# A change to a kernel

A Trainium2 kernel in raw Bass. Each change is traced through the code before it is run; then its result is given, and at the end why.

## The inputs

From the reference program:

~~~python
kernel_name = 'mk_gps_d2_gnn_r32_ae08c1'
~~~

The reference program's inputs, by name, type and shape:

~~~text
x: float32 [3125, 256]
src: int32 [50000]
dst: int32 [50000]
L0_gnn_theta_w: float32 [256, 256]
L0_gnn_theta_b: float32 [256]
L0_gnn_phi_w: float32 [256, 256]
L0_gnn_phi_b: float32 [256]
L0_mix_w_qkv: float32 [256, 768]
L0_mix_b_qkv: float32 [768]
L0_mix_norm_g: float32 [256]
L0_mix_norm_b: float32 [256]
L0_mix_w_fc1: float32 [256, 768]
L0_mix_b_fc1: float32 [768]
L0_mix_w_fc2: float32 [768, 256]
L0_mix_b_fc2: float32 [256]
L0_ffn_Wr: float32 [256, 8]
L0_ffn_br: float32 [8]
L0_ffn_W1: float32 [8, 256, 256]
L0_ffn_b1: float32 [8, 256]
L0_ffn_g1: float32 [8, 256]
L0_ffn_be1: float32 [8, 256]
L0_ffn_m1: float32 [8, 256]
L0_ffn_v1: float32 [8, 256]
L0_ffn_W2: float32 [8, 256, 256]
L0_ffn_b2: float32 [8, 256]
L0_ffn_g2: float32 [8, 256]
L0_ffn_be2: float32 [8, 256]
L0_ffn_m2: float32 [8, 256]
L0_ffn_v2: float32 [8, 256]
L0_ffn_Wo: float32 [8, 256, 256]
L0_ffn_bo: float32 [8, 256]
L1_gnn_W1l: float32 [256, 256]
L1_gnn_b1l: float32 [256]
L1_gnn_W1r: float32 [256, 256]
L1_gnn_W2l: float32 [256, 256]
L1_gnn_b2l: float32 [256]
L1_gnn_W2r: float32 [256, 256]
L1_gnn_W3l: float32 [256, 256]
L1_gnn_b3l: float32 [256]
L1_gnn_W3r: float32 [256, 256]
L1_mix_t: float32 [4]
L1_mix_w_qkv: float32 [256, 384]
L1_mix_mem_kv: float32 [2, 4, 32, 4]
L1_mix_w_out: float32 [128, 256]
L1_mix_b_out: float32 [256]
L1_mix_g_out: float32 [256]
L1_mix_g_pre: float32 [256]
L1_ffn_attention_mask: float32 [8, 1, 1, 128]
L1_ffn_wr: float32 [256, 1]
L1_ffn_br: float32 [1]
L1_ffn_w1: float32 [256, 1024]
L1_ffn_b1: float32 [1024]
L1_ffn_w2: float32 [1024, 256]
L1_ffn_b2: float32 [256]
~~~

## The kernel

This version passes the check below. Parts that the changes do not touch are left out, as marked.

~~~python
from contextlib import ExitStack
import concourse.bass as bass
from concourse import mybir
F32 = mybir.dt.float32
F16 = mybir.dt.float16
BF16 = mybir.dt.bfloat16
I32 = mybir.dt.int32
ALU = mybir.AluOpType
ACT = mybir.ActivationFunctionType
AX = mybir.AxisListType
N = 3125
E = 50000
D = 256
P = 128
KH = D // P
B = 125
NB = N // B
T = 448
NT = -(-N // T)
NP = NT * T
EC = E // B
WS = 64.0
W = NP + P
FOLD = 512.0
SPARE = -(-E // W)
WC = 4
WE = WC * B
L = E // B
RING, WB = 2 * NB, 10
NONE = B
HALVES = (slice(0, 112), slice(112, B))
# ... lines 32 to 34 left out
NEXP = 8
HID1 = 4 * D
WP, PB = 8, 4
SG = 5
EDGED = 10
LATE = 3 * NT * NEXP
TOPK = int(0.5 * N) - 1
BIG = 3.3895313892515355e38
ROUND = 12582912.0
ROW = 2 * D + 1
DIGITS = [(28, 7)] + [(s, 15) for s in range(24, -1, -4)]
class Steps:
    def __init__(self, eng, sem):
        self.eng, self.sem, self.base, self.n = eng, sem, 0, 0
    def __call__(self, ins):
        self.n += 1
        ins.then_inc(self.sem, 1)
        self.eng.wait_ge(self.sem, self.base + self.n)
    def turn(self, t, per_turn):
        self.base, self.n = t * per_turn, 0
class Scope(ExitStack):
    def __init__(self, nc, stage):
        super().__init__()
        self.nc, self.stage, self.sems = nc, stage, []
    def sb(self, name, shape, dt=F32):
        return self.enter_context(self.nc.sbuf_tensor(f"{self.stage}_{name}", shape, dt))
    def sem(self, name):
        self.sems.append(self.nc.alloc_semaphore(f"{self.stage}_{name}"))
        return self.sems[-1]
    def __exit__(self, *error):
        if self.sems and not error[0]:
            self.nc.clear_and_free_semaphores(self.sems)
            self.nc.all_engine_barrier()
        return super().__exit__(*error)
class Part(ExitStack):
    def __init__(self, nc, scope, stage):
        super().__init__()
        self.nc, self.scope, self.stage = nc, scope, stage
    def sb(self, name, shape, dt=F32):
        return self.enter_context(self.nc.sbuf_tensor(f"{self.stage}_{name}", shape, dt))
    def sem(self, name):
        return self.scope.sem(f"{self.stage}_{name}")
# ... lines 77 to 86 left out
            def _(pool):
                nc.gpsimd.iota(row_i[:], [[1, P]], base=0, channel_multiplier=0).then_inc(made, 1)
                nc.gpsimd.iota(col_i[:], [[0, 1]], base=0, channel_multiplier=1).then_inc(made, 1)
                nc.gpsimd.iota(spare[:], [[1, L]], base=N * W, channel_multiplier=L).then_inc(made, 1)
# ... lines 91 to 107 left out
def cols(t, width=T):
    return bass.ds(t * width, width)
def half(h):
    return slice(h * P, (h + 1) * P)
def edges(nc, c, src, dst, x, xT, dram, w, loads):
    assert (N + SPARE) * W < 1 << 24 and L == EC and E == B * L and L % WB == 0 and RING % WB == 0 and RING == 2 * NB
    M1 = HID0 // P
    NBAT, BATS = L // WB, RING // WB
    HOT = 16
    NH = EC // HOT
# ... lines 118 to 120 left out
    SCANS = 60
    AT = [SCANS + 48 * t + 7 * k // 2 for t in range(NT) for k in range(14)]
    COUNTS = L - LATE
    scans_by = lambda g: 3 * max(g - 4, 0) if g < 13 else 27 + 2 * (g - 13)
    counts_by = lambda k: (k - SCANS) * COUNTS // (L - SCANS)
    with Scope(nc, "edge") as s:
# ... lines 127 to 145 left out
        with ExitStack() as early:
            sb = lambda name, shape, dt=F32: early.enter_context(nc.sbuf_tensor(f"early_{name}", shape, dt))
# ... lines 148 to 153 left out
        with ExitStack() as late:
            sb = lambda name, shape, dt=F32: late.enter_context(nc.sbuf_tensor(f"mix0_{name}", shape, dt))
            q, sx, cen, hn = (sb(n, [P, KH, T]) for n in ("q", "sx", "cen", "hn"))
            sd = sb("sd", [P, T])
            hid = sb("hid", [P, M1, T])
        with ExitStack() as late:
            sb = lambda name, shape, dt=F32: late.enter_context(nc.sbuf_tensor(f"cells_{name}", shape, dt))
# ... lines 161 to 166 left out
        ps = c.ps
# ... lines 168 to 187 left out
        PE_N, ACT_N, DVE_N = 7 + M1, 3 + M1, 14
        runs = dram.runs[0:E, :].rearrange("(p k) f -> p k f", k=L)
        at = lambda t: slice(t * T, (t + 1) * T)
# ... lines 191 to 193 left out
        with nc.Block() as block:
            @block.sync
            def _(sp):
                with nc.allow_non_contiguous_dma(reason="ends of runs, blocks of 128 rows of weights"):
# ... lines 198 to 218 left out
                    sp.wait_ge(no_carry, 1)
                    sp.dma_start(dram.runs[E:E + 1, :], c.carry[NONE:NONE + 1, :]).then_inc(side_stored, 16)
                    sp.wait_ge(z_ready, 1)
                    for n in range(NBAT):
# ... lines 223 to 225 left out
                        if n == 8:
                            sp.wait_ge(rdo, 1)
                            sp.dma_start(dram.rdeg[0:N].rearrange("(a p) -> a p", p=B), rdeg_t[:]).then_inc(side_stored, 16)
                            sp.dma_start(dram.rdeg[N:NP].rearrange("(o p) -> o p", o=1), c.ones[0:1, 0:NP - N]).then_inc(side_stored, 16)
                            sp.wait_ge(part_out, 1)
                            sp.dma_start(dram.carry.rearrange("(a p) -> a p", p=B), carry_t[:]).then_inc(side_stored, 16)
                        if n == NBAT - 4:
                            sp.wait_ge(side_stored, 64)
                            sp.wait_ge(mixed, (NT - 1) * DVE_N + 5)
                            sp.dma_start(c.carry_rows, dram.carry.partition_broadcast(NONE + 1)).then_inc(rows_in, 16)
                        j = n - 10
                        if 0 <= j < NB:
# ... lines 238 to 261 left out
            def _(pe):
                mm = nc.tensor.matmul
                def turn(g, n):
                    pe.wait_ge(xn_ready, 4 * g + n)
                    for h in range(KH):
                        if g >= 2:
                            pe.wait_ge(taken, KH * (g - 2) + h + 1)
                        for i in range(n):
                            ins = nc.tensor.transpose(ps[KH * (g % 2) + h][:, B * i:B * (i + 1)], xn[:, 4 * g + i, half(h)], c.ident[0:B, 0:B])
                        ins.then_inc(turned, 1)
                def b_rows(j):
                    pe.wait_ge(taken, KH * (j // 4) + KH)
                    if j >= 3:
                        pe.wait_ge(b_out, j - 2)
                    for k in range(KH):
                        ins = mm(ps[b_bank(j)][0:B, 0:D], c.yn[:, k, B * j:B * (j + 1)], wb[:, k, :], start=(k == 0), stop=(k == KH - 1))
                    ins.then_inc(b_done, 1)
                def grams(j):
                    for h in range(KH):
                        mm(ps[4 + h][:, h * P:D], xn[:, j, half(h)], xn[:, j, h * P:D], start=(j == 0), stop=(j == NB - 1))
                        ins = mm(ps[h][:, 0:1], xn[:, j, half(h)], c.ones[0:B, 0:1], start=(j == 0), stop=(j == NB - 1))
                    ins.then_inc(xn_free, 1)
                def degrees(j):
                    pe.wait_ge(hot_ready, j + 1)
                    for k in range(HOT):
                        e = j * HOT + k
                        ins = mm(ps[7][0:B, 0:NB], oh_lo[:, j % 2, k, :], oh_hi[:, e, :], start=(e == 0), stop=(e == EC - 1))
                    ins.then_inc(hot_used, 1)
                for k in range(30):
                    mm(ps[6][:, 0:P], c.ident[:], c.ones[:], start=True, stop=True)
                for g, n in groups:
                    turn(g, n)
                    if g == 1:
                        pe.wait_ge(wb_ready, 1)
                    if g >= 1:
                        for j in range(4 * g - 4, 4 * g):
                            b_rows(j)
                b_rows(NB - 1)
                pe.wait_ge(b_out, NB)
                for j in range(NB):
                    grams(j)
                    if j % 2:
                        degrees(j // 2)
                for j in range(NB // 2, NB):
                    degrees(j)
                pe.wait_ge(deg_ready, 1)
                mm(ps[7][0:B, 0:NB], c.upto[0:B, 0:B], deg[:], start=True, stop=True)
                mm(ps[7][0:B, P:P + NB], c.ones[0:B, 0:B], deg[:], start=True, stop=True).then_inc(cum, 1)
                pe.wait_ge(gram_out, 1)
                nc.tensor.transpose(ps[6][:, D:D + P], gram[:, 0, P:D], c.ident[:])
# ... lines 312 to 314 left out
                pe.wait_ge(rd, 1)
                nc.tensor.transpose(ps[7][0:NB, 2 * P:2 * P + B], rdeg[:], c.ident[0:B, 0:B]).then_inc(rdt, 1)
                pe.wait_ge(rst_ready, 1)
                mm(ps[3][:, D:D + B], c.ones[0:1, :], rst_row[0:1, 0, :], start=True, stop=True).then_inc(rst_done, 1)
                pe.wait_ge(w.loaded, w.total)
                pe.wait_ge(gram_out, 2)
# ... lines 321 to 324 left out
                for k in range(KH):
                    mm(ps[2][0:1, 0:D], gram[:, k, D:D + 1], w.qkv[:, k, 2 * D:3 * D], start=(k == 0), stop=False)
                mm(ps[2][0:1, 0:D], cnt[0:1, 0:1], w.bqkv_row[0:1, 2 * D:3 * D], start=False, stop=True).then_inc(att_pe, 1)
                pe.wait_ge(part_ready, 1)
                nc.tensor.transpose(ps[7][0:NB, 3 * P:3 * P + B], part[:, 0], c.ident[0:B, 0:B]).then_inc(part_turned, 1)
                pe.wait_ge(att_v, 1)
                for h in range(KH):
# ... lines 332 to 339 left out
                def piece(t, k):
# ... lines 341 to 357 left out
                    elif k == 3:
                        pe_wait(mixed, DVE_N, 5)
                        product(nc, ps[6][:, 0:T], [c.mean_w[:]] * KH, [sx[:, i, :] for i in range(KH)]).then_inc(pe_done, 1)
                    elif k == 4:
                        pe_wait(act_done, ACT_N, 2)
                        product(nc, ps[7][:, 0:T], [c.mean_w[:]] * KH, [hid[:, i, :] for i in range(KH)]).then_inc(pe_done, 1)
                    elif 6 <= k < 6 + M1:
                        m = k - 6
# ... lines 366 to 388 left out
            def _(act):
                a = nc.scalar.activation
                for g, n in groups:
                    act.wait_ge(var_ready, g + 1)
                    a(dev[:, 4 * g:4 * g + n], mv[:, 4 * g:4 * g + n, 1], ACT.Sqrt, bias=c.eps5[0:B, 0:1]).then_inc(dev_ready, 1)
                    if g >= 1:
                        take(nc, act, c, ps, turned, taken, g - 1, 4)
# ... lines 396 to 405 left out
                def piece(t, k):
# ... lines 407 to 414 left out
                    elif k == 4:
                        act.wait_ge(pe_done, t * PE_N + 5)
                        a(sd[:], ps[7][:, 0:T], ACT.Sqrt, bias=c.eps5[:, 0:1]).then_inc(act_done, 1)
                    elif 6 <= k < 6 + M1:
                        m = k - 6
                        act.wait_ge(pe_done, t * PE_N + 6 + m)
                        a(hid[:, m, :], ps[6 + m % 2][:, 0:T], ACT.Gelu, bias=w.b1[:, m:m + 1]).then_inc(act_done, 1)
                for t in range(NT):
                    for k in range(14):
# ... lines 424 to 427 left out
            def _(dve):
                step = Steps(dve, own)
                v = nc.vector
                v.memset(before_p[:], -1).then_inc(cleared, 1)
                v.memset(c.carry[:], -BIG).then_inc(no_carry, 1)
                v.memset(c.xT[:, :, N:NP], 0.0)
                v.memset(c.yn[:, :, N:NP], 0.0)
# ... lines 435 to 438 left out
                def normed(g, n):
                    j = slice(4 * g, 4 * g + n)
                    dve.wait_ge(dev_ready, g + 1)
                    step(v.reciprocal(rs[:, j], dev[:, j]))
                    for j in range(4 * g, 4 * g + n):
                        v.tensor_scalar(xn[:, j, :], xt[:, j, :], mv[:, j, 0:1], rs[:, j:j + 1], ALU.subtract, ALU.mult).then_inc(xn_ready, 1)
# ... lines 445 to 489 left out
                def scan(k):
                    dve.wait_ge(gathered[k % RING], 16 * (k // RING + 1))
                    dve.wait_ge(scanned, k + 1)
                    last = ring[:, (k - 1) % RING, :] if k else c.carry[0:B, :]
                    v.scalar_tensor_tensor(ring[:, k % RING, :], last, w.keep[:, k:k + 1], ring[:, k % RING, :],
                                           ALU.min, ALU.max).then_inc(scanned, 1)
                for g in range(NH):
                    if g % 5 == 0:
# ... lines 498 to 509 left out
                v.tensor_scalar(c.has[:], deg[:], 0.0, None, ALU.is_gt)
                v.tensor_scalar(rdeg[:], deg[:], 1.0, None, ALU.max).then_inc(deg_ready, 1)
                dve.wait_ge(xn_free, NB)
                for h in range(KH):
# ... lines 514 to 625 left out
                for h in range(KH):
                    v.tensor_tensor_scan(full[:, h, :], w.reset[:], ps[h][:, 0:B], -BIG, ALU.min, ALU.max).then_inc(ends_scanned, 1)
                dve.wait_ge(counted, COUNTS + 2)
                make_cells(v, count_step, c, cell[:, EDGED:], dup[:, EDGED:], slice(EDGED, COUNTS))
def take(nc, act, c, ps, turned, taken, g, n):
    for h in range(KH):
        act.wait_ge(turned, KH * g + h + 1)
        nc.scalar.copy(c.yn[:, h, 4 * B * g:4 * B * g + n * B], ps[KH * (g % 2) + h][:, 0:n * B]).then_inc(taken, 1)
def count_equal(v, dve, c, keys, k, done, junk, counted):
    at = bass.ds(k, 1)
    dve.wait_ge(counted, done + 1)
    v.scalar_tensor_tensor(junk, keys, c.key_c[:, at],
                           c.later[:, bass.ds(L - 1 - k, L)], ALU.is_equal, ALU.mult, accum_out=c.cnt[:, at]).then_inc(counted, 1)
def make_cells(v, step, c, cell, dup, at):
    step(v.tensor_scalar(dup, c.cnt[:, at], 1024.0, None, ALU.is_ge))
    step(v.tensor_tensor(cell, c.spare[:, at], c.key_c[:, at], ALU.subtract))
    step(v.tensor_tensor(cell, cell, dup, ALU.mult))
    step(v.tensor_tensor(cell, c.key_c[:, at], cell, ALU.add))
    step(v.tensor_copy(c.cell_idx[:, at], cell))
    step(v.tensor_scalar(dup, dup, -1.0, 1.0, ALU.mult, ALU.add))
    step(v.tensor_tensor(c.cell_val[:, at], c.cnt[:, at], dup, ALU.mult))
def place_cells(nc, c, dram, pool, first, last, made=None):
    per = LATE // NT
    for k in range(first, last):
        if made and k >= L - LATE and (k - L + LATE) % per == 0:
            pool.wait_ge(made, (k - L + LATE) // per + 1)
        if k >= WP * PB and k % WP == 0:
            pool.wait_ge(c.placed[k // WP % PB], 16 * WP * (k // WP // PB))
        nc.gpsimd.indirect_dma_start(dram.adj_flat, bass.IndirectOffsetOnAxis(ap=c.cell_idx[:, k:k + 1], axis=0),
                                     c.cell_val[:, k:k + 1], None).then_inc(c.placed[k // WP % PB], 16)
def product3(nc, out, lhs, rhs, start=True, stop=True):
    n = 3 * len(lhs)
    terms = [z for (ah, al), (bh, bl) in zip(lhs, rhs) for z in ((ah, bh), (ah, bl), (al, bh))]
    for i, (a, b) in enumerate(terms):
        ins = nc.tensor.matmul(out, a, b, start=(start and i == 0), stop=(stop and i == n - 1))
    return ins
def product(nc, out, lhs, rhs):
    for k, (a, b) in enumerate(zip(lhs, rhs)):
        ins = nc.tensor.matmul(out, a, b, start=(k == 0), stop=(k == len(lhs) - 1))
    return ins
def join_norm_gate(nc, c, sc, dram, w, loads, plan, made):
    w.total = 16 * sum(sem is w.loaded for _, _, sem in plan)
    G4 = -(-NB // 4)
    size = lambda g: min(4, NB - 4 * g)
    at = lambda g: slice(4 * B * g, 4 * B * g + size(g) * B)
    wide = lambda g: size(g) * B
    MR = 8
    mats, first, second = loads
    with Part(nc, sc, "join") as s:
        m = s.sb("m", [B, MR, D])
        hot = s.sb("hot", [NONE + 1, NP])
        t1 = s.sb("t1", [P, 4 * B])
        y = s.sb("y", [P, 2, KH, 4 * B])
        sq = s.sb("sq", [P, KH, 4 * B])
        lg, mx = s.sb("lg", [B, NB, NEXP]), s.sb("mx", [B, NB])
        br = s.sb("br", [B, NEXP])
        Wrh, Wrl = s.sb("Wrh", [P, KH, NEXP], F16), s.sb("Wrl", [P, KH, NEXP], F16)
        wr_high, wr_low = s.sem("wr_high"), s.sem("wr_low")
        sd, rs = s.sb("sd", [B, 2, 4]), s.sb("rs", [B, 2, 4])
        br_in, hot_ready, spread = s.sem("br_in"), s.sem("carry_hot"), s.sem("carry_spread")
        got = [s.sem(f"m_got{i}") for i in range(MR)]
        masked, turned, joined, own = s.sem("m_masked"), s.sem("m_turned"), s.sem("joined"), s.sem("join_steps")
        mean_done, centred, sq_ready, var_done = s.sem("mean_done"), s.sem("centred"), s.sem("sq_ready"), s.sem("var_done")
        sd_ready, rs_ready, rs_spread, scaled = s.sem("sd_ready"), s.sem("rs_ready"), s.sem("rs_spread"), s.sem("scaled")
# ... lines 690 to 694 left out
        ps = c.ps
        def sync(sp):
# ... lines 697 to 704 left out
            for k in range(2):
                sp.wait_ge(w_copied[k], (G4 + 1 - k) // 2)
            sp.dma_start(dram.gate[:, :], hot[0:NEXP, :]).then_inc(gate_stored, 16)
            sp.wait_ge(gate_stored, 16)
        def gpsimd(pool):
            placed = EDGED
            for j in range(NB):
                if j >= MR:
                    n = 4 if j == MR else j % 2
                    place_cells(nc, c, dram, pool, placed, placed + n)
                    placed += n
                    pool.wait_ge(turned, 2 * ((j - MR) // 4) + 2)
                nc.gpsimd.indirect_dma_start(m[:, j % MR, :], None, dram.runs[:, :],
                                             bass.IndirectOffsetOnAxis(ap=c.last_idx[:, j:j + 1], axis=0)).then_inc(got[j % MR], 16)
            place_cells(nc, c, dram, pool, placed, L, made)
        def scalar(act):
            act.wait_ge(w.loaded, w.total)
            nc.scalar.activation(Wrh[:], w.Wr[:], ACT.Copy, scale=WS).then_inc(wr_high, 1)
            act.wait_ge(eps_ready, 1)
            for i in range(2):
                nc.scalar.activation(w.bn[:, i, 4], w.bn[:, i, 4], ACT.Sqrt, bias=c.eps3[:, 0:1]).then_inc(bn_sd, 1)
            def highs(n):
                src, hi, _, loaded, total = parts[n]
                act.wait_ge(loaded, total)
                nc.scalar.activation(hi, src, ACT.Copy, scale=WS).then_inc(split_high, 1)
            for t in range(2, G4 + 3):
                g = t - 3
                if g >= 0:
                    act.wait_ge(var_done, g + 1)
                    if g >= 2:
                        act.wait_ge(rs_ready, g - 1)
                    nc.scalar.activation(sd[:, g % 2, 0:size(g)], ps[3][0:B, 0:size(g)], ACT.Sqrt, bias=c.eps5[0:B, 0:1]).then_inc(sd_ready, 1)
                highs(t - 2)
                if g >= 0:
                    act.wait_ge(scaled, g + 1)
                    nc.scalar.copy(c.eh[:, :, at(g)], y[:, g % 2, :, 0:wide(g)]).then_inc(high, 1)
                g = t - 2
                if g < G4:
                    act.wait_ge(centred, g + 1)
                    if g >= 1:
                        act.wait_ge(var_done, g)
                    nc.scalar.activation(sq[:, :, 0:wide(g)], y[:, g % 2, :, 0:wide(g)], ACT.Square).then_inc(sq_ready, 1)
            act.wait_ge(ready, 1)
            nc.scalar.activation(lg[:], lg[:], ACT.Exp).then_inc(ex, 1)
            for n in range(G4 + 1, len(parts)):
                highs(n)
            for g in range(1, G4, 2):
                act.wait_ge(w_turned, g + 1)
                nc.scalar.copy(hot[0:NEXP, at(g)], ps[g][0:NEXP, 0:wide(g)]).then_inc(w_copied[1], 1)
        def vector(dve):
            v = nc.vector
            step = Steps(dve, own)
            v.tensor_scalar(hot[:, 0:N], c.carry_rows, c.col[0:NONE + 1, 0:1], None, ALU.is_equal).then_inc(hot_ready, 1)
            v.memset(c.eps3[:], 1e-3).then_inc(eps_ready, 1)
            v.memset(hot[:, N:NP], 0.0)
# ... lines 760 to 769 left out
                    step(v.tensor_tensor(w.scale[:, i], g, sv, ALU.mult))
                    step(v.tensor_tensor(b, b, m_, ALU.subtract))
                    step(v.tensor_tensor(b, b, w.scale[:, i], ALU.mult))
                    step(v.tensor_tensor(w.shift[:, i], b, be, ALU.add))
                    step(v.tensor_scalar(w.scale[:, i], w.scale[:, i], 1.0 / WS, None, ALU.mult))
                v.tensor_scalar(w.bo[:], w.bo[:], WS, None, ALU.mult)
            def lows(n):
                src, hi, lo, _, _ = parts[n]
                dve.wait_ge(split_high, n + 1)
                v.scalar_tensor_tensor(lo, src, WS, hi, ALU.mult, ALU.subtract).then_inc(split_low, 1)
            for t in range(G4 + 3):
                if t < G4:
                    for j in range(4 * t, 4 * t + size(t)):
                        dve.wait_ge(got[j % MR], 16 * (j // MR + 1))
                        dve.wait_ge(spread, j + 1)
                        v.tensor_tensor(m[:, j % MR, :], m[:, j % MR, :], ps[6 + j % 2][0:B, 0:D], ALU.max).then_inc(masked, 1)
                if t >= 3:
                    g = t - 3
                    dve.wait_ge(sd_ready, g + 1)
                    if g >= 2:
                        dve.wait_ge(rs_spread, g - 1)
                    v.reciprocal(rs[:, g % 2, 0:size(g)], sd[:, g % 2, 0:size(g)]).then_inc(rs_ready, 1)
                if 1 <= t <= G4:
                    g = t - 1
                    for h in range(KH):
                        dve.wait_ge(turned, 2 * g + h + 1)
                        step(v.tensor_tensor(t1[:, 0:wide(g)], ps[h][:, 0:wide(g)], c.a[:, h, at(g)], ALU.add))
                        ins = v.scalar_tensor_tensor(c.xT[:, h, at(g)], t1[:, 0:wide(g)], 0.0, c.xT[:, h, at(g)], ALU.max, ALU.add)
                        if h == 0:
                            step(ins)
                    ins.then_inc(joined, 1)
                if t == 1:
                    fold_bn()
                if t >= 3:
                    g = t - 3
                    dve.wait_ge(rs_spread, g + 1)
                    for h in range(KH):
                        ins = v.tensor_tensor(y[:, g % 2, h, 0:wide(g)], y[:, g % 2, h, 0:wide(g)], ps[4][:, 0:wide(g)], ALU.mult)
                    ins.then_inc(scaled, 1)
                if 2 <= t <= G4 + 1:
                    g = t - 2
                    dve.wait_ge(mean_done, g + 1)
# ... lines 812 to 816 left out
                if t >= 3:
                    g = t - 3
                    dve.wait_ge(high, g + 1)
                    dve.wait_ge(scaled, g + 1)
                    v.scalar_tensor_tensor(c.el[:, :, at(g)], y[:, g % 2, :, 0:wide(g)], 1.0, c.eh[:, :, at(g)], ALU.mult, ALU.subtract).then_inc(lowed, 1)
                if 3 <= t < G4 + 2:
                    lows(t - 3)
# ... lines 824 to 829 left out
            v.tensor_tensor(lg[:], lg[:], wide_mx, ALU.subtract).then_inc(ready, 1)
            for n in range(G4 - 1, len(parts) - 4):
                lows(n)
            dve.wait_ge(ex, 1)
            step(v.tensor_reduce(mx[:], lg[:], AX.X, ALU.add))
            step(v.reciprocal(mx[:], mx[:]))
            v.tensor_tensor(lg[:], lg[:], wide_mx, ALU.mult).then_inc(ready, 1)
            for g in range(0, G4, 2):
                dve.wait_ge(w_turned, g + 1)
                v.tensor_copy(hot[0:NEXP, at(g)], ps[g][0:NEXP, 0:wide(g)]).then_inc(w_copied[0], 1)
                lows(len(parts) - 4 + g // 2)
        def tensor(pe):
            def spread_carry(j):
                if j >= 2:
                    pe.wait_ge(masked, j - 1)
                nc.tensor.matmul(ps[6 + j % 2][0:B, 0:D], hot[:, B * j:B * (j + 1)], c.carry[:], start=True, stop=True).then_inc(spread, 1)
            def gate_logits(g):
                if g == 0:
                    pe.wait_ge(wr_low, 1)
                pe.wait_ge(lowed, g + 1)
                for j in range(4 * g, 4 * g + size(g)):
                    tok = slice(B * j, B * (j + 1))
                    ins = product3(nc, ps[5][0:B, NEXP * j:NEXP * (j + 1)], [(c.eh[:, k, tok], c.el[:, k, tok]) for k in range(KH)],
                                   [(Wrh[:, k, :], Wrl[:, k, :]) for k in range(KH)])
                ins.then_inc(logits, 1)
            pe.wait_ge(hot_ready, 1)
            for j in range(4):
                spread_carry(j)
            for t in range(G4 + 3):
                if t + 1 < G4:
                    for j in range(4 * t + 4, 4 * t + 4 + min(2, size(t + 1))):
                        spread_carry(j)
                if t >= 3:
                    g = t - 3
                    pe.wait_ge(rs_ready, g + 1)
                    if g >= 1:
                        pe.wait_ge(scaled, g)
                    for j in range(size(g)):
                        ins = nc.tensor.transpose(ps[4][:, B * j:B * (j + 1)], rs[:, g % 2, j:j + 1].to_broadcast([B, P]), c.ident[0:B, 0:B])
                    ins.then_inc(rs_spread, 1)
                if t < G4:
                    pe.wait_ge(masked, 4 * t + size(t))
                    if t >= 1:
                        pe.wait_ge(joined, t)
                    for h in range(KH):
                        for i in range(size(t)):
                            ins = nc.tensor.transpose(ps[h][:, B * i:B * (i + 1)], m[:, (4 * t + i) % MR, half(h)], c.ident[0:B, 0:B])
                        ins.then_inc(turned, 1)
                if t >= 4:
                    gate_logits(t - 4)
                if 1 <= t <= G4:
                    g = t - 1
                    pe.wait_ge(joined, g + 1)
                    if g >= 1:
                        pe.wait_ge(centred, g)
                    product(nc, ps[2][:, 0:wide(g)], [c.mean_w[:]] * KH, [c.xT[:, k, at(g)] for k in range(KH)]).then_inc(mean_done, 1)
                if 2 <= t <= G4 + 1:
                    g = t - 2
                    pe.wait_ge(sq_ready, g + 1)
                    if g >= 1:
                        pe.wait_ge(sd_ready, g)
                    for j in range(size(g)):
                        ins = product(nc, ps[3][0:B, j:j + 1], [sq[:, k, B * j:B * (j + 1)] for k in range(KH)], [c.mean_w[:, 0:1]] * KH)
                    ins.then_inc(var_done, 1)
                if t + 1 < G4:
                    for j in range(4 * t + 6, 4 * t + 4 + size(t + 1)):
                        spread_carry(j)
            gate_logits(G4 - 1)
            pe.wait_ge(ready, 2)
            for g in range(G4):
                for i in range(size(g)):
                    ins = nc.tensor.transpose(ps[g][0:NEXP, B * i:B * (i + 1)], lg[:, 4 * g + i, :], c.ident[0:B, 0:B])
                ins.then_inc(w_turned, 1)
        out = Names()
        out.sync, out.tensor, out.scalar, out.vector = sync, tensor, scalar, vector
        out.gpsimd, out.split_low, out.pieces, out.lowed, out.groups, out.w_copied = gpsimd, split_low, len(parts), lowed, G4, w_copied
        return out
def experts(nc, c, sc, w, dram, made, join):
    with Part(nc, sc, "experts") as s:
# ... lines 909 to 915 left out
        ps = c.ps
# ... lines 917 to 921 left out
        K = NEXP
        def sync(sp):
            sp.wait_ge(join.split_low, join.pieces)
            sp.dma_start(gT[:], dram.gate[:, 0:T]).then_inc(gt_in, 16)
            for e in range(K):
                sp.dma_start(gb[e][:], dram.gate[e, 0:T].partition_broadcast(P)).then_inc(gb_in[e], 16)
            with sp.Fori(1, NT) as t:
                for e in range(K):
                    sp.wait_ge(dm, K * (t - 1) + e + 1)
                    sp.dma_start(gb[e][:], dram.gate[e, cols(t)].partition_broadcast(P)).then_inc(gb_in[e], 16)
                sp.dma_start(gT[:], dram.gate[:, cols(t)]).then_inc(gt_in, 16)
        def back(t, e, lag):
            return not (isinstance(t, int) and t == 0 and e < lag), (e - lag) % K, K * t + e - lag
# ... lines 935 to 937 left out
            def first(t, e):
                pe.wait_ge(low1, K * t + e + 1)
                for h in range(KH):
                    product3(nc, ps[h][:, 0:T], parts(w.W1, e, h),
                             [(c.eh[:, k, cols(t)], c.el[:, k, cols(t)]) for k in range(KH)]).then_inc(l1, 1)
            def second(e, n):
                pe.wait_ge(low1, n + 2)
                if not (isinstance(n, int) and n == 0):
                    pe.wait_ge(dm, n)
                for h in range(KH):
                    product3(nc, ps[4 + h][:, 0:T], parts(w.W2, e, h), slot(h1h, h1l, e)).then_inc(l2, 1)
            def last(t, e, n):
                if e == 0:
                    pe.wait_ge(dx, t + 1)
                    pe.wait_ge(gt_in, 16 * t + 16)
                    for h in range(KH):
                        nc.tensor.matmul(ps[6 + h][:, 0:T], w.bo[:, half(h)], gT[:], start=True, stop=False)
                pe.wait_ge(dw, n + 1)
                for h in range(KH):
                    ins = product3(nc, ps[6 + h][:, 0:T], parts(w.Wo, e, h), slot(hwh, hwl, e), start=False, stop=(e == K - 1))
                ins.then_inc(lo, 1)
            def tile(t, steps=K):
                for e in range(steps):
                    if steps == K:
                        first(t, e)
                    there, f, n = back(t, e, 3)
                    if there:
                        last(t, f, n)
                    there, f, n = back(t, e, 1)
                    if there and (steps == K or e < 1):
                        second(f, n)
# ... lines 969 to 978 left out
            def relu(out, bank, i, h, e):
                return a(out, ps[bank][:, 0:T], ACT.Relu, bias=w.shift[:, i, h, e:e + 1], scale=w.scale[:, i, h, e:e + 1])
# ... lines 981 to 1056 left out
def between(nc, c, sc, dram, w, z, rows, staged, qT, ctx, loads, mixed):
    H = HEADS1 * HD1
    RW = 3 * H + 1
    G4 = -(-NB // WC)
    PAIRS = -(-NB // 2)
    zh, zl = z
    size = lambda g: min(WC, NB - WC * g)
    at = lambda g: slice(WE * g, WE * g + size(g) * B)
    wide = lambda g: size(g) * B
# ... lines 1066 to 1070 left out
    with Part(nc, sc, "between") as s:
        sq = s.sb("sq", [P, KH, WE])
        sd, sdv, rs, nr, r = s.sb("sd", [B, WC]), s.sb("sdv", [B, WC]), s.sb("rs", [B, WC]), s.sb("nr", [B, WC]), s.sb("r", [B, NB])
# ... lines 1074 to 1077 left out
        ps, y = c.ps, c.yn
        own = s.sem("b_steps")
        mean_done, centred, sq_ready, var_done = s.sem("mean_done"), s.sem("centred"), s.sem("sq_ready"), s.sem("var_done")
        sd_ready, rs_ready, spread, scaled = s.sem("sd_ready"), s.sem("rs_ready"), s.sem("rs_spread"), s.sem("scaled")
# ... lines 1082 to 1090 left out
        def adj_begins(queue, n):
            queue.wait_ge(ctx_done, 1)
            for b in range(PB):
                queue.wait_ge(c.placed[b], 16 * WP * len(range(b, L // WP, PB)))
            load_adj(queue, dram, w.adj, w.adj_in, 0, n)
        def sync(sp):
            first, rest = loads
            sp.wait_ge(mixed.added, mixed.added_total)
            with nc.allow_non_contiguous_dma(reason="weights in blocks of 128 rows"):
                for dst, src in first:
                    sp.dma_start(dst, src).then_inc(first_in, 16)
                for dst, src in rest:
                    sp.dma_start(dst, src).then_inc(w.loaded, 16)
            adj_begins(sp, 0)
        def tensor(pe):
            def qkv(j):
                if j >= 2:
                    pe.wait_ge(qkv_out, j - 1)
                product3(nc, ps[5 + j % 2][0:B, 0:3 * H], [(c.yh[:, k, tok(j)], c.yl[:, k, tok(j)]) for k in range(KH)],
                         [(mh[:, k, :], ml[:, k, :]) for k in range(KH)]).then_inc(qkv_done, 1)
            pe.wait_ge(mixed.added, mixed.added_total)
            for t in range(G4 + 3):
                if t < G4:
                    if t:
                        pe.wait_ge(centred, t)
                    product(nc, ps[0][:, 0:wide(t)], [c.mean_w[:]] * KH, [c.xT[:, k, at(t)] for k in range(KH)]).then_inc(mean_done, 1)
                if 2 <= t <= G4 + 1:
                    g = t - 2
# ... lines 1119 to 1144 left out
                if t < G4:
                    pe.wait_ge(sq_ready, t + 1)
                    if t:
                        pe.wait_ge(sd_ready, t)
                    for i, j in enumerate(blocks(t)):
                        ins = product(nc, ps[1][0:B, i:i + 1], [sq[:, k, B * i:B * (i + 1)] for k in range(KH)], [c.mean_w[:, 0:1]] * KH)
# ... lines 1151 to 1156 left out
                if t < G4:
# ... lines 1158 to 1162 left out
                    for i in range(size(t)):
                        ins = nc.tensor.transpose(ps[2][:, B * i:B * (i + 1)], rs[:, i:i + 1].to_broadcast([B, P]), c.ident[0:B, 0:B])
                    ins.then_inc(spread, 1)
                if 1 <= t <= G4:
                    for j in blocks(t - 1)[2:]:
                        qkv(j)
            pe.wait_ge(mx_ready, 1)
            nc.tensor.transpose(ps[7][0:B, 0:P], nmx[:, 0:1].to_broadcast([P, B]), c.ident[:]).then_inc(mx_spread, 1)
            pe.wait_ge(km_ready, 1)
            nc.tensor.transpose(ps[0][0:MEM, 0:P], km[:], c.ident[:])
            nc.tensor.transpose(ps[0][0:MEM, P:2 * P], w.mv[:], c.ident[:]).then_inc(mem_turned, 1)
            pe.wait_ge(zl_out, PAIRS)
            for j in range(NB):
# ... lines 1176 to 1178 left out
            pe.wait_ge(mem_out, 1)
            nc.tensor.matmul(ps[3][:, 0:P + 1], memT[:, 0, 0:P], memT[:, 1, :], start=False, stop=True).then_inc(ctx_done, 1)
        def scalar(act):
            a = nc.scalar.activation
            def split(n):
                src, hi, _ = pieces[n]
                a(hi, src, ACT.Copy, scale=WS).then_inc(split_high, 1)
            def rows_out(j):
                act.wait_ge(qkv_done, j + 1)
                act.wait_ge(r_ready, j // WC + 1)
                a(rows[:, j, 0:3 * H], ps[5 + j % 2][0:B, 0:3 * H], ACT.Identity, scale=r[:, j:j + 1]).then_inc(qkv_out, 1)
            act.wait_ge(mixed.added, mixed.added_total)
            for t in range(G4 + 3):
                if t < G4:
                    act.wait_ge(centred, t + 1)
                    if t:
                        act.wait_ge(var_done, t)
                    a(sq[:, :, 0:wide(t)], y[:, :, at(t)], ACT.Square).then_inc(sq_ready, 1)
                if t >= 3:
                    act.wait_ge(q_turned, t - 2)
                    nc.scalar.copy(qT[:, at(t - 3)], ps[2][:, 0:wide(t - 3)]).then_inc(qT_out, 1)
                if 1 <= t <= G4:
                    for p in pairs(t - 1):
# ... lines 1202 to 1208 left out
                if t < G4:
# ... lines 1210 to 1212 left out
                    a(sd[:, 0:size(t)], ps[1][0:B, 0:size(t)], ACT.Sqrt, bias=c.eps5[0:B, 0:1])
                    a(sdv[:, 0:size(t)], ps[1][0:B, 0:size(t)], ACT.Sqrt, scale=float(D)).then_inc(sd_ready, 1)
                if 1 <= t <= G4:
                    for j in blocks(t - 1):
# ... lines 1217 to 1229 left out
            act.wait_ge(mx_ready, 1)
            a(km[:], w.mk[:], ACT.Exp, bias=nmx[:, 0:1]).then_inc(km_ready, 1)
            for i in range(5):
                k = rows[:, 5 * i:5 * i + 5, H:2 * H]
# ... lines 1234 to 1236 left out
        def vector(dve):
            v = nc.vector
            step = Steps(dve, own)
            def q_of(g):
                mx = qm[:, WC * g:WC * g + size(g), :]
                return (mx, rows[:, WC * g:WC * g + size(g), 0:H].rearrange("p j (h d) -> p j h d", d=HD1),
                        mx.unsqueeze(3).to_broadcast([B, size(g), HEADS1, HD1]))
            def low(n):
                src, hi, lo = pieces[n]
                dve.wait_ge(split_high, n + 1)
                v.scalar_tensor_tensor(lo, src, WS, hi, ALU.mult, ALU.subtract).then_inc(split_low, 1)
# ... lines 1248 to 1255 left out
            for t in range(G4 + 2):
# ... lines 1257 to 1261 left out
                if t >= 2:
                    g = t - 2
                    dve.wait_ge(k_turned, g + 1)
                    v.tensor_reduce(mx8[:, g:g + 1], ps[7][:, 0:wide(g)], AX.X, ALU.max).then_inc(k_max, 1)
                    mx, q, over = q_of(g)
                    step(v.tensor_reduce(mx, q, AX.X, ALU.max))
# ... lines 1268 to 1274 left out
                if t < G4:
                    dve.wait_ge(sd_ready, t + 1)
                    if t:
                        dve.wait_ge(spread, t)
                    v.reciprocal(rs[:, 0:size(t)], sd[:, 0:size(t)]).then_inc(rs_ready, 1)
                if t >= 2:
                    mx, q, over = q_of(t - 2)
# ... lines 1282 to 1286 left out
                if t < G4:
                    dve.wait_ge(spread, t + 1)
                    for h in range(KH):
                        ins = v.tensor_tensor(y[:, h, at(t)], y[:, h, at(t)], ps[2][:, 0:wide(t)], ALU.mult)
# ... lines 1291 to 1309 left out
            dve.wait_ge(w.loaded, w.total)
            v.tensor_reduce(mx8[:, G4:G4 + 1], w.mk[:], AX.X, ALU.max).then_inc(k_max, 1)
            dve.wait_ge(k_max, G4 + 1)
            step(v.tensor_reduce(nmx[:], mx8[:], AX.X, ALU.max))
# ... lines 1314 to 1329 left out
def load_adj(sp, dram, adj, adj_in, t, g):
    rows = dram.adj[B * (NB // SG) * g:B * (NB // SG) * (g + 1), cols(t)]
    for p in HALVES:
        sp.dma_start(adj[g][p], rows.rearrange("(j p) d -> p j d", p=B)[p]).then_inc(adj_in[g], 16)
def sage_layer(nc, c, w, dram, s, u, layer, z, fold, extra, prev=None, mix=None, tail=None):
    JG = NB // SG
    MPE, MACT, MDVE = 3, 2, 10
# ... lines 1337 to 1339 left out
    ps = c.ps
# ... lines 1341 to 1349 left out
        sq, yo = (free[:, k * KH * T:(k + 1) * KH * T].rearrange("p (k n) -> p k n", n=T) for k in range(2))
        oT, g16 = free[:, 4 * T:5 * T], s.sb("g16", [P, KH])
    DVE_N = 6
    if tail:
# ... lines 1354 to 1359 left out
        ROWS = [(e0, e1 - e0) for e0, e1 in zip([0] + ends, ends)]
        tail.last_rows = ROWS[NT - 1]
        bank = lambda i: ps[2 + i // 2][0:B, i % 2 * D:i % 2 * D + D]
    def sync(sp):
        def store_rows(t):
            sp.wait_ge(row_ready, t + 1)
            store_rows_of(sp, dram, tail, t, *ROWS[t])
        def load(t, g):
            load_adj(sp, dram, adj, adj_in, t, g)
# ... lines 1369 to 1394 left out
    def tensor(pe):
        mm = nc.tensor.matmul
        parts = lambda W, k, at: (W[0][:, layer, k, at], W[1][:, layer, k, at])
        for j in range(old, NB):
# ... lines 1399 to 1407 left out
            product3(nc, ps[2 + j % 4][0:B, 0:D], [(c.yh[:, k, tok], c.yl[:, k, tok]) for k in range(KH)],
                     [parts(w.gl, k, slice(0, D)) for k in range(KH)]).then_inc(z_done, 1)
        def ends():
            pe.wait_ge(extra_in, 16) if old else pe.wait_ge(zl_out, NB)
            for j in range(NB):
                for z in (zh, zl):
                    ins = mm(ps[4][0:B, 0:D], extra[:, j, :], z[:, j, :], start=(j == 0 and z is zh), stop=(j == NB - 1 and z is zl))
            ins.then_inc(extra_done, 1)
        if not old:
            ends()
        def attention(t, g):
            if g == 0:
                pe.wait_ge(mown, MDVE * t + 1)
                product(nc, ps[2][:, 0:T], [ctx[:]], [qT[:, cols(t)]]).then_inc(mpe, 1)
            elif g == 1:
                pe.wait_ge(mown, MDVE * t + 2)
                for h in range(KH):
                    ins = product(nc, ps[3 - h][:, 0:T], [w.wout[:, half(h)]], [oT[:]])
                ins.then_inc(mpe, 1)
            elif g == 3:
                pe.wait_ge(mact, MACT * t + 1)
                product(nc, ps[3][:, 0:T], [c.ones[:]] * KH, [sq[:, k, :] for k in range(KH)]).then_inc(mpe, 1)
        def rows(t):
            j, n = ROWS[t]
            pe.wait_ge(own, DVE_N * (t + 1) + 1)
            if t:
                pe.wait_ge(row_ready, t)
            for i in range(n):
                for h in range(KH):
                    ins = nc.tensor.transpose(bank(i)[:, half(h)], c.xT[:, h, B * (j + i):B * (j + i + 1)], c.ident[:])
            ins.then_inc(row_turned, 1)
        def itself(t):
            pe.wait_ge(own, DVE_N * t + 1)
            for h in range(KH):
                ins = product3(nc, ps[6 + h][:, 0:T], [parts(w.gr, k, half(h)) for k in range(KH)],
                               [(c.yh[:, k, cols(t)], c.yl[:, k, cols(t)]) for k in range(KH)])
            ins.then_inc(own_done, 1)
# ... lines 1445 to 1481 left out
    def scalar(act):
# ... lines 1483 to 1485 left out
        def z_ends():
            act.wait_ge(extra_done, 1)
            nc.scalar.activation(zh[:, NB, :], ps[4][0:B, 0:D], ACT.Copy, scale=1.0 / FOLD).then_inc(zh_out, 1)
        def tile(t, late=False):
            if mix:
                act.wait_ge(mown, MDVE * t + 4)
                nc.scalar.activation(sq[:], yo[:], ACT.Square).then_inc(mact, 1)
                act.wait_ge(mpe, MPE * t + 3)
                nc.scalar.activation(rr[:], ps[3][:, 0:T], ACT.Sqrt).then_inc(mact, 1)
            if late:
                z_ends()
            act.wait_ge(own, DVE_N * t + 6)
            nc.scalar.copy(c.yh[:, :, cols(t)], u[:]).then_inc(high, 1)
# ... lines 1499 to 1515 left out
        step, mstep = Steps(dve, own), Steps(dve, mown)
# ... lines 1517 to 1528 left out
        def z_ends():
            dve.wait_ge(zh_out, NB - old + 1)
            v.scalar_tensor_tensor(zl[:, NB, :], ps[4][0:B, 0:D], 1.0 / FOLD, zh[:, NB, :], ALU.mult, ALU.subtract).then_inc(zl_out, 1)
# ... lines 1532 to 1624 left out
            def _(sp):
                for l in (l0, l1, l2):
                    l.sync(sp)
            @block.tensor
            def _(pe):
                for l in (l0, l1, l2):
                    l.tensor(pe)
            @block.scalar
            def _(act):
                for l in (l0, l1, l2):
                    l.scalar(act)
            @block.vector
            def _(dve):
                for l in (l0, l1, l2):
                    l.vector(dve)
def store_rows_of(sp, dram, tail, t, j, n):
    for p in HALVES:
        for to, from_ in ((dram.rows2, tail.rr[p, 0:n, :]), (tail.out, tail.rr[p, 0:n, D:2 * D])):
            sp.dma_start(to[B * j:B * (j + n), :].rearrange("(i p) f -> p i f", p=B)[p], from_).then_inc(tail.stored[t % 2], 16)
def ffn_chosen(nc, c, tail, dram, out):
    M1 = HID1 // P
    SLOTS = -(-TOPK // B)
    REST = TOPK - B * (SLOTS - 1)
    GROUPS = [(0, 1)] + [(k, min(4, SLOTS - k)) for k in range(1, SLOTS, 4)]
    FAR = 4096.0
    TURN_AT = lambda g: 2 if g else M1 - 1
# ... lines 1651 to 1667 left out
        ps = c.ps
        own, summed, parts = s.sem("f_steps"), s.sem("f_summed"), s.sem("f_parts")
        masks, ranked, hot, named, idx_ready = (s.sem(n) for n in ("masks", "ranked", "hot", "named", "idx_ready"))
# ... lines 1671 to 1674 left out
        wide = lambda g: GROUPS[g][1] * B
        at = lambda g: slice(B * GROUPS[g][0], B * GROUPS[g][0] + wide(g))
        with nc.Block() as block:
            @block.sync
            def _(sp):
                store_rows_of(sp, dram, tail, NT - 1, *tail.last_rows)
# ... lines 1681 to 1684 left out
                def total(n):
                    dve.wait_ge(summed, n + 1)
                    return ps[n % 2][0:B, :]
# ... lines 1688 to 1727 left out
                def lows(g):
                    dve.wait_ge(x_high, g + 1)
                    for h in range(KH):
                        ins = v.tensor_tensor(xl[:, h, at(g)], ps[6 + h][:, 0:wide(g)], xh[:, h, at(g)], ALU.subtract)
                    ins.then_inc(x_low, 1)
                def finish(k):
                    dve.wait_ge(f2, k + 1)
                    if k >= 2:
                        dve.wait_ge(y_out, k - 1)
                    v.scalar_tensor_tensor(y[:, k % 2, :], ps[4 + k % 2][0:B, 0:D], 1.0 / WS, tail.b2[:], ALU.mult, ALU.add).then_inc(evacuated, 1)
                    dve.wait_ge(evacuated, k + 1)
                    v.scalar_tensor_tensor(ob[:, k, :], y[:, k % 2, :], rows[:, k, 2 * D:2 * D + 1], rows[:, k, D:2 * D], ALU.mult, ALU.add).then_inc(y_out, 1)
# ... lines 1740 to 1761 left out
                def turn(g):
                    first, n = GROUPS[g]
                    if g:
                        pe.wait_ge(x_low, g)
                    for k in range(first, first + n):
                        pe.wait_ge(got[k], 16)
                    for h in range(KH):
                        for i in range(n):
                            ins = nc.tensor.transpose(ps[6 + h][:, B * i:B * (i + 1)], rows[:, first + i, half(h)], c.ident[0:B, 0:B])
                    ins.then_inc(turned, 1)
                def up(g, m):
                    n = M1 * g + m
                    if m == 0:
                        pe.wait_ge(x_low, g + 1)
                    if n >= 4:
                        pe.wait_ge(g1, n - 3)
                    product3(nc, ps[n % 4][:, 0:wide(g)], [(tail.w1[0][:, k * HID1 + m * P:k * HID1 + (m + 1) * P], tail.w1[1][:, k * HID1 + m * P:k * HID1 + (m + 1) * P]) for k in range(KH)],
                             [(xh[:, k, at(g)], xl[:, k, at(g)]) for k in range(KH)]).then_inc(f1, 1)
                def down(g, i):
                    k = GROUPS[g][0] + i
                    pe.wait_ge(low if g else low0, M1 * max(g, 1))
                    if k >= 2:
                        pe.wait_ge(evacuated, k - 1)
                    tok = slice(B * i, B * (i + 1))
                    product3(nc, ps[4 + k % 2][0:B, 0:D], [(hh[:, g % 2, m, tok], hl[:, g % 2, m, tok]) for m in range(M1)],
                             [(tail.w2[0][:, m * D:(m + 1) * D], tail.w2[1][:, m * D:(m + 1) * D]) for m in range(M1)]).then_inc(f2, 1)
# ... lines 1788 to 1798 left out
                def highs(g):
                    act.wait_ge(turned, g + 1)
                    for h in range(KH):
                        ins = nc.scalar.copy(xh[:, h, at(g)], ps[6 + h][:, 0:wide(g)])
                    ins.then_inc(x_high, 1)
# ... lines 1804 to 1826 left out
                def place(k):
                    n = B if k < SLOTS - 1 else REST
                    pool.wait_ge(y_out, k + 1)
                    nc.gpsimd.indirect_dma_start(out[:, :], bass.IndirectOffsetOnAxis(ap=idx[0:n, k:k + 1], axis=0),
                                                 ob[0:n, k, :], None).then_inc(placed, 16)
# ... lines 1832 to 1845 left out
def rows128(a):
    return a.rearrange("(k p) m -> p k m", p=P)
def build(nc, i, out):
    dram = Names()
    internal = lambda name, shape, dt=F32: nc.dram_tensor(name, shape, dt, kind="Internal").ap()
# ... lines 1851 to 1854 left out
    dram.carry = internal("carry_of", (N,))
# ... lines 1856 to 1858 left out
    with Scope(nc, "all") as s:
        c = Names()
        c.ps = [s.enter_context(nc.psum_tensor(f"bank{b}", [P, 512], F32)) for b in range(8)]
        c.row = s.sb("row", [P, P])
        c.row_b = s.sb("row_b", [B, B], BF16)
        c.ident = s.sb("ident", [P, P])
# ... lines 1865 to 1873 left out
        c.ones = s.sb("ones", [P, P])
        c.mean_w = s.sb("mean_w", [P, P])
        c.eps5 = s.sb("eps5", [P, 1])
# ... lines 1877 to 1881 left out
        c.carry = s.sb("carry", [NONE + 1, D])
# ... lines 1883 to 1956 left out
                def _(sp):
                    for part in (join, mixed, degrees):
                        part.sync(sp)
                @block.tensor
                def _(pe):
                    for part in (join, mixed, degrees):
                        part.tensor(pe)
                @block.scalar
                def _(act):
                    for part in (join, mixed, degrees):
                        part.scalar(act)
                @block.vector
                def _(dve):
                    for part in (join, mixed, degrees):
                        part.vector(dve)
# ... lines 1972 to 1994 left out
def kernel(**a):
# ... lines 1996 to 2020 left out
    for k, v in arrays.items():
        i.__dict__[k[3:]] = nc.dram_tensor(k, v.shape, mybir.dt.from_np(v.dtype), kind="ExternalInput").ap()
    out = nc.dram_tensor("out_x", (N, D), F32, kind="ExternalOutput").ap()
# ... lines 2024 to 2027 left out
~~~

## The check

Each version is built for the chip and then run in the instruction-level simulator with its race detector on. The run must end, and the outputs must be finite and agree with the reference within bounds. A version can fail by a data race, a semaphore race, a deadlock, NaN or inf, wrong values, a read of memory that it has not written, or a refusal by the build. The simulator fills memory that was never written with NaN and refuses most reads of bytes that still belong to an earlier tile.

## Change 1, to the kernel above

~~~diff
--- before.py
+++ after.py
@@ -670,6 +670,8 @@
     at = lambda g: slice(4 * B * g, 4 * B * g + size(g) * B)
     wide = lambda g: size(g) * B
     MR = 8
+    m_bank = lambda g, h: ((0, 1), (3, 7))[g % 2][h]
+    of_carry = lambda j: slice(D * (j % 2), D * (j % 2) + D)
     mats, first, second = loads
     with Part(nc, sc, "join") as s:
         m = s.sb("m", [B, MR, D])
@@ -733,7 +735,7 @@
                     act.wait_ge(var_done, g + 1)
                     if g >= 2:
                         act.wait_ge(rs_ready, g - 1)
-                    nc.scalar.activation(sd[:, g % 2, 0:size(g)], ps[3][0:B, 0:size(g)], ACT.Sqrt, bias=c.eps5[0:B, 0:1]).then_inc(sd_ready, 1)
+                    nc.scalar.activation(sd[:, g % 2, 0:size(g)], ps[5][0:B, 2 * P:2 * P + size(g)], ACT.Sqrt, bias=c.eps5[0:B, 0:1]).then_inc(sd_ready, 1)
                 highs(t - 2)
                 if g >= 0:
                     act.wait_ge(scaled, g + 1)
@@ -782,7 +784,7 @@
                     for j in range(4 * t, 4 * t + size(t)):
                         dve.wait_ge(got[j % MR], 16 * (j // MR + 1))
                         dve.wait_ge(spread, j + 1)
-                        v.tensor_tensor(m[:, j % MR, :], m[:, j % MR, :], ps[6 + j % 2][0:B, 0:D], ALU.max).then_inc(masked, 1)
+                        v.tensor_tensor(m[:, j % MR, :], m[:, j % MR, :], ps[6][0:B, of_carry(j)], ALU.max).then_inc(masked, 1)
                 if t >= 3:
                     g = t - 3
                     dve.wait_ge(sd_ready, g + 1)
@@ -793,7 +795,7 @@
                     g = t - 1
                     for h in range(KH):
                         dve.wait_ge(turned, 2 * g + h + 1)
-                        step(v.tensor_tensor(t1[:, 0:wide(g)], ps[h][:, 0:wide(g)], c.a[:, h, at(g)], ALU.add))
+                        step(v.tensor_tensor(t1[:, 0:wide(g)], ps[m_bank(g, h)][:, 0:wide(g)], c.a[:, h, at(g)], ALU.add))
                         ins = v.scalar_tensor_tensor(c.xT[:, h, at(g)], t1[:, 0:wide(g)], 0.0, c.xT[:, h, at(g)], ALU.max, ALU.add)
                         if h == 0:
                             step(ins)
@@ -842,7 +844,7 @@
             def spread_carry(j):
                 if j >= 2:
                     pe.wait_ge(masked, j - 1)
-                nc.tensor.matmul(ps[6 + j % 2][0:B, 0:D], hot[:, B * j:B * (j + 1)], c.carry[:], start=True, stop=True).then_inc(spread, 1)
+                nc.tensor.matmul(ps[6][0:B, of_carry(j)], hot[:, B * j:B * (j + 1)], c.carry[:], start=True, stop=True).then_inc(spread, 1)
             def gate_logits(g):
                 if g == 0:
                     pe.wait_ge(wr_low, 1)
@@ -869,11 +871,11 @@
                     ins.then_inc(rs_spread, 1)
                 if t < G4:
                     pe.wait_ge(masked, 4 * t + size(t))
-                    if t >= 1:
-                        pe.wait_ge(joined, t)
+                    if t >= 2:
+                        pe.wait_ge(joined, t - 1)
                     for h in range(KH):
                         for i in range(size(t)):
-                            ins = nc.tensor.transpose(ps[h][:, B * i:B * (i + 1)], m[:, (4 * t + i) % MR, half(h)], c.ident[0:B, 0:B])
+                            ins = nc.tensor.transpose(ps[m_bank(t, h)][:, B * i:B * (i + 1)], m[:, (4 * t + i) % MR, half(h)], c.ident[0:B, 0:B])
                         ins.then_inc(turned, 1)
                 if t >= 4:
                     gate_logits(t - 4)
@@ -889,7 +891,7 @@
                     if g >= 1:
                         pe.wait_ge(sd_ready, g)
                     for j in range(size(g)):
-                        ins = product(nc, ps[3][0:B, j:j + 1], [sq[:, k, B * j:B * (j + 1)] for k in range(KH)], [c.mean_w[:, 0:1]] * KH)
+                        ins = product(nc, ps[5][0:B, 2 * P + j:2 * P + j + 1], [sq[:, k, B * j:B * (j + 1)] for k in range(KH)], [c.mean_w[:, 0:1]] * KH)
                     ins.then_inc(var_done, 1)
                 if t + 1 < G4:
                     for j in range(4 * t + 6, 4 * t + 4 + size(t + 1)):
~~~

### Trace

1. The hunks in order:
- Names: `m_bank(g, h)` gives banks 0, 1 for even groups and 3, 7 for odd ones; `of_carry(j)` gives columns 0:256 for even j and 256:512 for odd j.
- ACT `sd`: the variance is read from `ps[5][0:B, 256:256+size]`, formerly `ps[3]`.
- DVE mask: the carry is read from `ps[6]`, half j % 2, formerly bank 6 + j % 2.
- DVE join: `t1` is read from `ps[m_bank(g, h)]`, formerly `ps[h]`.
- PE `spread_carry`: writes `ps[6]`, half j % 2.
- PE turning of m: the wait becomes `joined >= t - 1` from t = 2 (it was `joined >= t` from t = 1), into `m_bank(t, h)`.
- PE variance: written to `ps[5]` at column 256 + j.

2. Shapes and legality. NB = 25, so G4 = 7; group 6 has one block and the others four. A group in `m_bank` is at most 4 * 125 = 500 fp32 columns, under the 512 of a bank. The carry halves end at column 512 exactly. Logits end at 8 * 25 = 200 and variances use 256 to 259, so the columns are disjoint within bank 5. Every operand stays fp32, written by TensorE and read by VectorE or ScalarE, which may access PSUM. No SBUF is added. This closes.

3. Turned m, two buffers deep. Does the weaker wait let a bank be overwritten before the join reads it?
- t = 0 writes banks 0, 1.
- t = 1 writes 3, 7 with no `joined` wait, but no earlier group of this part used them now that the variance has left bank 3.
- t = 2 writes 0, 1 after `joined >= 1`; that increment sits on the h = 1 join of group 0, whose h = 0 reads were passed through `step`.
- t = 3 writes 3, 7 after `joined >= 2`, which covers group 1.
- t = 6 writes 0, 1 after `joined >= 5`, which covers group 4.

While group g is read, PE can write only the other pair: g = 2 in 0, 1 against group 3 in 3, 7. Within one group, bank 0 is read after `turned >= 2g + 1` while h = 1 goes into another bank. The `product` for the mean also waits for `joined >= g + 1` in the same turn. The reuse closes on the `joined` wait.

4. The m ring in SBUF. Could the Pool refill `m[:, j % 8]` before the transposes have read it? `pool.wait_ge(turned, 2 * ((j - MR) // 4) + 2)` gives 2 for j = 8 and 4 for j = 12. The `turned` counts still rise by two a group in group order. For j = 24 the wait is 2 * 4 + 2 = 10, covering group 4, which held block 16 in slot 0. Unaltered and sound.

5. Variance and logits in bank 5. Can PE write logits while ACT reads variances? At turn t the variance of g = t - 2 follows `gate_logits(t - 4)` on the same PE queue. ACT then reads after `var_done >= g + 1`. The next logits are in turn t + 1, after `pe.wait_ge(rs_ready, g + 1)` for that same g. `rs_ready` comes from the DVE reciprocal, which waited for `sd_ready >= g + 1`, the increment of the ACT read. For g = 0: variance at t = 2, `rs_ready >= 1` at t = 3, first logits at t = 4. For g = 6: variance at t = 8, `rs_ready >= 7` at t = 9, then `gate_logits(5)` and `gate_logits(6)`. So ACT's read is finished before any later PE write of bank 5.

6. Accumulation bits in bank 5. The Trainium skill's PSUM page says `first_mm` clears the bits of the whole bank over the written quadrants but not the data. Could a variance start break an open logits group? Each `product3` over six terms ends before the next block starts, and each `product` of two terms ends before another group; both are issued on PE in order. No two groups are open at once, so finished logits keep their data. The final reader of logits is in lines left out; the logits columns themselves did not move.

7. Carry in bank 6. Which accesses can overlap? PE starts with
`for j in range(4): spread_carry(j)`,
where the wait `if j >= 2: pe.wait_ge(masked, j - 1)` is unaltered.
- j = 0: no wait on DVE; writes columns 0:256, `spread` = 1.
- j = 1: no wait on DVE; writes columns 256:512, `spread` = 2.

DVE for block 0 waits for `got[0] >= 16` and `spread >= 1`, then reads `ps[6]` columns 0:256. Nothing makes it wait for `spread >= 2`, and nothing makes matmul 1 wait for `masked >= 1`. The read of block 0 and the matmul of block 1 are therefore unordered.

8. Is a later order hidden elsewhere for that pair?
- j = 2 waits for `masked >= 1`, so block 0 is done; but block 1 may be under DVE read in columns 256:512 while matmul 2 writes columns 0:256.
- j = 4 at turn 0 waits for `masked >= 3`, blocks 0 to 2; block 3 may be under read.
- j = 12 waits for `masked >= 11`; block 11, in the other half, may be under read. At t = 2 its place precedes `pe.wait_ge(masked, 12)`, while earlier turns waited only for `masked >= 8`.
- j = 24 waits for `masked >= 23`; block 23 may be under read.

Bytes never overlap, since j and j - 2 share a half and that reuse is ordered. The bank, however, is the same, and so are partitions 0 to 124, all four quadrants. Formerly j and j - 1 lay in banks 6 and 7, so the same wait distance was safe.

9. Does disjointness in columns suffice? The skill's PSUM page states that a TensorE write and a VectorE read of one bank and quadrant at the same time collide even at disjoint columns, and that guarding is by bank and quadrant, not by address. No semaphore supplies that guard for j against j - 1 in the pairs traced above. Timing can help at the first trips, where `got` waits for DMAs and both initial matmuls may already be finished, but from j = 2 the matmul is released by the mask of block j - 2, just when DVE goes on to block j - 1, so overlap becomes likely.

10. Remaining places. The final transposes write banks 0 to 6 after `ready >= 2`, by which time all joins, masks and variances are done. The semaphore counts of `spread`, `masked`, `var_done` and `sd_ready` are unaltered, so no wait becomes unmeetable; the looser `joined` wait cannot add a cycle.

11. Weighing: the turned banks and the shared bank 5 are ordered by `joined` and by the `sd_ready` to `rs_ready` chain. In the pairs traced, the carry's two halves in bank 6 lack any order between TensorE's write of block j and VectorE's read of block j - 1. The forecast is a PSUM bank conflict met early in the join; the remaining doubt is whether the check follows banks rather than bytes.

Verdict before the run: it fails with a data race (chance of passing: 14 in 100).

### Result

The version failed with a data race.

~~~text
PsumBankConflict: PSUM bank conflict (core 0): DVE READ(bank6) and the earlier PE WRITE(bank6) both use PSUM bank 6, partitions 0-31, and nothing orders them: the earlier instruction is PE instruction #927 and engine DVE is only synchronized with PE instructions through #926.
Prior Instruction I-6780 :  PE Matmult out=[dt.float32@bank6_set+256:[[512, 125], [1, 256]]] in=[dt.float32@all_carry_set:[[256, 126], [1, 256]], dt.float32@join_hot_set+125:[[3136, 126], [1, 125]]] start_tensor_calc=True stop_tensor_calc=True tile_size=(128, 128) tile_position=(0, 0)  update:S[mid_join_carry_spread]++1
Current Instruction I-9138 : DVE TensorTensor wait:S[mid_join_carry_spread]>=1 out=[dt.float32@join_m_set:[[2048, 125], [1, 256]]] in=[dt.float32@join_m_set:[[2048, 125], [1, 256]], dt.float32@bank6_set:[[512, 125], [1, 256]]] op=AluOpType.max  update:S[mid_join_m_masked]++1
~~~

## Trying a fix

Steps 7 to 9 found it: PE #927 is `spread_carry(1)` writing `bank6` from column 256, against DVE's mask of block 0 with `spread>=1`. Block j must await `masked >= j`; block 4t + 5 must also move below `rs_spread`, or that wait deadlocks.

~~~diff
--- before.py
+++ after.py
@@ -843,6 +843,6 @@
         def tensor(pe):
             def spread_carry(j):
-                if j >= 2:
-                    pe.wait_ge(masked, j - 1)
+                if j >= 1:
+                    pe.wait_ge(masked, j)
                 nc.tensor.matmul(ps[6][0:B, of_carry(j)], hot[:, B * j:B * (j + 1)], c.carry[:], start=True, stop=True).then_inc(spread, 1)
             def gate_logits(g):
@@ -860,5 +860,5 @@
             for t in range(G4 + 3):
                 if t + 1 < G4:
-                    for j in range(4 * t + 4, 4 * t + 4 + min(2, size(t + 1))):
+                    for j in range(4 * t + 4, 4 * t + 4 + min(1, size(t + 1))):
                         spread_carry(j)
                 if t >= 3:
@@ -895,5 +895,5 @@
                     ins.then_inc(var_done, 1)
                 if t + 1 < G4:
-                    for j in range(4 * t + 6, 4 * t + 4 + size(t + 1)):
+                    for j in range(4 * t + 5, 4 * t + 4 + size(t + 1)):
                         spread_carry(j)
             gate_logits(G4 - 1)
~~~

Each carry matmul now follows the previous mask, so bank 6 has one user at a time. The risk is deadlock: the top spread needs only masks of DVE turn t, and the bottom ones need turn t + 1, whose printed waits PE has already fed. Block 24 is still issued once, at t = 5. Left-out reads of the logits in bank 5 remain a doubt, likely placed after the loop. Chance of passing: 86 in 100.

The patched version passed the check.

The pass bears out the cause. In the patched version, `masked >= j` orders the mask of block j - 1 before the matmul of block j, which cures the fault with no more order than one bank needs. It gives up computing the next carry block during a mask, but keeps the bank layout. Moving block 4t + 5 was not tested alone, and the place of the logits reads is a guess at left-out lines. The try is wrong that PE has already fed the printed waits of DVE turn t + 1: that turn's `rs_spread` wait is fed only in PE turn t + 1. The bottom spreads need only the masks that open turn t + 1, which come before that wait, so no deadlock follows. The patched version was not run on a chip.

## Why change 1 failed

The deciding rule is the Trainium skill's PSUM page: accesses by different engines must be ordered by bank and quadrant, even at disjoint columns. Before the change, neighbouring carry blocks lay in different banks, and `masked` ordered blocks j and j - 2, which shared one. A chip would be harmed where the two accesses overlap: the page gives error 1004 and wrong read data. Not run there.

The trace in hindsight. Step 7 decided it, with the exact pair; steps 8 and 9 supplied the bank rule.

Step 8 is false in "earlier turns waited only for `masked >= 8`": at the end of turn 1 `spread_carry(11)` waits for `masked >= 10`. Block 11 can still be under read, so the point stands.

Step 7 is false in "no wait on DVE": `pe.wait_ge(hot_ready, 1)` comes first and DVE raises it, though that orders nothing against the mask read.

The first result settles step 11's doubt: the check follows banks, not bytes. The failure did not test the banks 0, 1, 3, 7 and the shared bank 5; the patched version kept them and passed.

To carry over. When two alternating PSUM buffers on the same partitions are packed into column halves of one bank, recheck each wait by bank and quadrant: a distance that orders block j against j - 2 leaves the TensorE write of j unordered against the VectorE read of j - 1.
